# A change to a kernel

A Trainium2 kernel in raw Bass. Each change is traced through the code before it is run; then its result is given, and at the end why.

## The kernel

This version passes the check below. Parts that the changes do not touch are left out, as marked.

~~~python
from contextlib import ExitStack
import concourse.bass as bass
from concourse import mybir
P = 128
WIN = 64
TILES = 4
GE = P * TILES
HEADS, HD = 8, 16
RAD, SPH, HID = 64, 32, 256
EPS = 1e-5
AVG_NEIGHBORS = 16.0
UNROLL = 4
FIRST, LAST = 3, 2
DEG_UNROLL = 2
CHUNK = 4
# ... lines 16 to 22 left out
class Step:
# ... lines 24 to 35 left out
    def slot(self, k):
        return self.c % k
    def round(self, k):
        per_pass = (self.total - self.slot(k) + k - 1) // k
        return self.p * per_pass + self.i * (self.unroll // k) + self.c // k
# ... lines 41 to 44 left out
class MlpSemaphores:
    def __init__(self, sem, sems, w):
        self.s_x = sems(f"s_x_{w}_", 2)
        self.s_hi = sem(f"s_hi_{w}")
        self.s_lo = sem(f"s_lo_{w}")
# ... lines 50 to 62 left out
def at(eng, value):
    return value if isinstance(value, int) else eng.snap(value)
def ds(start, size):
    return bass.DynSlice(start, size)
def build(nc, x, x_pad, src_idx, src_e, dst_e, dst_row, dst_first, cut_e, rad_t, sph_t, w_l0, b_l0, rad_w0, rad_b0,
          rad_w1, rad_b1, sph_w0, sph_b0, sph_w1, sph_b1, wq, wk, wv, out):
    N, D = x.shape
    NB = x_pad.shape[1]
    NP = NB * P
    G = dst_row.shape[0]
    COLS = G * TILES
    WINDOWS = NP // WIN
# ... lines 75 to 78 left out
    CHUNKS = -(-NB // CHUNK)
    XS_DVE = 0, NB * 3 // 10, NB * 6 // 10
    XS_ACT = NB * 6 // 10, NB * 8 // 10, NB
    HI = NP // WIN
    with ExitStack() as ctx:
        def sb(name, shape, dt=F32):
            return ctx.enter_context(nc.sbuf_tensor(name, shape, dt))
        def sem(name):
            return ctx.enter_context(nc.semaphore(name))
        def sems(name, k):
            return [sem(f"{name}{i}") for i in range(k)]
        first_d = nc.dram_tensor("first_d", (1, PAIRS), F32).ap()
        relrow_d = nc.dram_tensor("relrow_d", (G, GE), BF16).ap()
# ... lines 92 to 106 stand in the diff
        prod = sb("prod", [P, 2, TILES * D])
        w_sb = sb("w_sb", [P, 2, TILES * D])
        msg = sb("msg", [P, 2, TILES, D])
        red = sb("red", [P, 2, TILES, HEADS])
        alpha = sb("alpha", [P, 2, TILES, HEADS])
        rel0 = sb("rel0", [P, COLS])
        rel = sb("rel", [P, COLS])
        cut = sb("cut", [P, COLS])
        relrow0 = sb("relrow0", [PAIRS, 2, GE])
        relrow = sb("relrow", [PAIRS, 2, GE], BF16)
# ... lines 117 to 120 left out
        iota_win = sb("iota_win", [P, WIN])
        iota_part = sb("iota_part", [P, 1])
# ... lines 123 to 126 left out
        dinv = sb("dinv", [P, NB])
        deg = sb("deg", [P, NB])
        w_l0_sb = sb("w_l0_sb", [P, D])
        b_l0_sb = sb("b_l0_sb", [P, D])
        wqkv = sb("wqkv", [P, 3 * D])
        w0_raw = sb("w0_raw", [P, 2, HID])
        w0_hi = sb("w0_hi", [P, 2, HID], F32R)
        w0_lo = sb("w0_lo", [P, 2, HID], F32R)
        b0 = sb("b0", [P, 4])
        w1 = sb("w1", [P, 4, D])
        b1_row = sb("b1_row", [1, 3, D])
        b1_parts = sb("b1_parts", [1, 3, TILES * D], BF16)
        b1_bf = sb("b1_bf", [3, TILES * D], BF16)
# ... lines 140 to 145 stand in the diff
        dig_i = sb("dig_i", [P, 2, COLS], I32)
        dig = sb("dig", [P, 2, DEG_STEPS * DEG_COLS], BF16)
        iota_dig = sb("iota_dig", [P, WIN, DEG_COLS], BF16)
        iota_tmp = sb("iota_tmp", [P, WIN, DEG_COLS])
        lo_hot = sb("lo_hot", [P, 2, WIN, DEG_COLS], BF16)
        hi_hot = sb("hi_hot", [P, 2, HI, DEG_COLS], BF16)
        dst_ei = sb("dst_ei", [P, COLS], I32)
        dst_rowi = sb("dst_rowi", [PAIRS, 2, GE], I32)
# ... lines 154 to 161 stand in the diff
        hid_ps = bank[0:4]
        w_ps = bank[4]
        q_ps = bank[5:7]
        sum_ps = bank[7]
        sum1_ps = bank[5:7]
        s_dst = sem("s_dst")
        s_src = sem("s_src")
        s_wts = sem("s_wts")
        s_const = sem("s_const")
        s_first = sem("s_first")
# ... lines 172 to 181 left out
        s_pass1 = sem("s_pass1")
        s_idx1 = sems("s_idx1_", 4)
        s_gath1 = sems("s_gath1_", 4)
        s_hot1 = sem("s_hot1")
        s_sum1 = sem("s_sum1")
        s_acc1 = sem("s_acc1")
        s_conv = sem("s_conv")
        s_row = sem("s_row")
        s_bn = sem("s_bn")
        s_mv = sem("s_mv")
# ... lines 192 to 204 stand in the diff
        s_relrow = sem("s_relrow")
        s_idx2 = sems("s_idx2_", 4)
        s_gath2 = sems("s_gath2_", 4)
        s_rr = sems("s_rr", 2)
        s_qw = sems("s_qw", 2)
        mlp1, mlp2 = MlpSemaphores(sem, sems, 1), MlpSemaphores(sem, sems, 2)
        s_wcopy = sem("s_wcopy")
        s_wstore = sems("s_wstore", 2)
        s_wload = sems("s_wload", 2)
        s_hott = sem("s_hott")
# ... lines 215 to 221 left out
        s_acc2 = sem("s_acc2")
        s_ftr = sem("s_ftr")
        s_frow = sem("s_frow")
        s_fbn = sem("s_fbn")
        s_fmv = sem("s_fmv")
        s_fvar = sem("s_fvar")
        s_fstd = sem("s_fstd")
        s_finv = sem("s_finv")
        s_fshift = sem("s_fshift")
# ... lines 231 to 237 stand in the diff
        @block.sync
        def _(sp):
            sp.dma_start(src_i[:, :], src_e).then_inc(s_src, 16)
            sp.dma_start(base_i[:, :], dst_first).then_inc(s_dst, 16)
            sp.dma_start(dst_ei[:, :], dst_e).then_inc(s_dst, 16)
            sp.dma_start(dst_rowi[:, :, :], dst_row.rearrange("(p j) e -> p j e", j=2)).then_inc(s_dst, 16)
            sp.dma_start(x_raw, x_pad).then_inc(s_wts, 16)
            sp.dma_start(cut[:, :], cut_e).then_inc(s_wts, 16)
            sp.dma_start(w_l0_sb[:, :], w_l0).then_inc(s_wts, 16)
            sp.dma_start(b_l0_sb[:, :], b_l0.partition_broadcast(P)).then_inc(s_wts, 16)
            for j, w in enumerate((wq, wk, wv)):
                sp.dma_start(wqkv[:, j * D:(j + 1) * D], w).then_inc(s_wts, 16)
# ... lines 250 to 253 left out
            for j, b in enumerate((rad_b0, sph_b0)):
                sp.dma_start(b0[:, 2 * j:2 * j + 2], b.rearrange("(c p) -> p c", p=P),
                             allow_slow_non_contiguous=True).then_inc(s_wts, 16)
            for j, w in enumerate((rad_w1, sph_w1)):
                sp.dma_start(w1[:, 2 * j:2 * j + 2, :], w.rearrange("(c p) f -> p c f", p=P)).then_inc(s_wts, 16)
            for j, b in enumerate((rad_b1, sph_b1)):
                sp.dma_start(b1_row[0:1, j, :], b.rearrange("(o f) -> o f", o=1)).then_inc(s_wts, 16)
            sp.wait_ge(s_set, SET.first)
            sp.dma_start(first_d, base_f[0:1, :]).then_inc(s_first, 16)
            sp.wait_ge(s_first, 16)
            sp.dma_start(base_f[:, :], first_d[0, :].partition_broadcast(P)).then_inc(s_firstb, 16)
# ... lines 265 to 276 left out
            def load_features(s, mlp, odd):
                edge = at(sp, (s.n * 2 + odd) * GE)
                if not s.before(2):
                    sp.wait_ge(mlp.s_lo, (s - 2).tick + 1)
                sp.dma_start(xraw[:, s.slot(2), 0, :], rad_t[:, ds(edge, GE)]).then_inc(mlp.s_x[s.slot(2)], 16)
                for j in range(2):
                    sp.dma_start(xraw[j * SPH:(j + 1) * SPH, s.slot(2), 1, :],
                                 sph_t[:, ds(edge, GE)]).then_inc(mlp.s_x[s.slot(2)], 16)
            def load_idx(s, s_idx, s_gath):
                first = at(sp, s.n * 2)
                if not s.before(4):
                    for j in range(2):
                        sp.wait_ge(s_gath[2 * s.slot(2) + j], ((s - 4).round(2) + 1) * 16 * TILES)
                sp.dma_start(idx[:, s.slot(4), :].rearrange("p (j t) -> p j t", j=2),
                             src_idx[:, ds(first, 2), :]).then_inc(s_idx[s.slot(4)], 16)
            def store_weights(s):
                row = at(sp, s.n * P)
                sp.wait_ge(s_wcopy, s.tick + 1)
                sp.dma_start(w_d[ds(row, P), :],
                             w_sb[:, s.slot(2), :]).then_inc(s_wstore[s.slot(2)], 16)
# ... lines 297 to 302 left out
                    store_weights(s - 2)
                    store_weights(s - 1)
                    store_weights(s)
            with sp.Fori(0, n_pass) as p:
                run_steps(sp, PAIRS, sweep1, p)
                sp.wait_ge(s_acc1, p * PAIRS + PAIRS)
                sp.sem_inc(s_sp_pass, 1)
                for j in range(2):
                    sp.wait_ge(s_wstore[j], (p + 1) * 16 * ((PAIRS + 1 - j) // 2))
# ... lines 312 to 323 stand in the diff
                load_features(s, mlp2, 1)
                row, first = at(sp, s.n * P), at(sp, s.n * 2)
# ... lines 326 to 339 stand in the diff
                             w_d[ds(row, P), :]).then_inc(s_wload[a], 16)
            with sp.Fori(0, n_pass) as p:
                sp.wait_ge(s_pass2, p * 4 + 3)
                sp.dma_start(relrow_d.rearrange("(p j) e -> p j e", j=2), relrow[:, :, :]).then_inc(s_relrow, 16)
                sp.wait_ge(s_relrow, p * 16 + 16)
                run_steps(sp, PAIRS, sweep2, p)
                sp.wait_ge(s_acc2, p * PAIRS + PAIRS)
                sp.sem_inc(s_sp_pass, 1)
            for c in range(CHUNKS):
                sp.wait_ge(s_fnorm, blocks(c)[-1] + 1)
                full = [b for b in blocks(c) if (b + 1) * P <= N]
                if full:
                    sp.dma_start(out[full[0] * P:(full[-1] + 1) * P, :].rearrange("(b p) f -> p b f", p=P),
                                 nodes[:, full[0]:full[-1] + 1, :]).then_inc(s_out, 16)
            if N % P:
                sp.dma_start(out[N // P * P:N, :], nodes[0:N % P, N // P, :]).then_inc(s_out, 16)
            sp.wait_ge(s_out, 16 * (-(-(N // P) // CHUNK) + (1 if N % P else 0)))
        @block.gpsimd
        def _(pool):
            pool.iota(iota_tmp[:, :, :], [[1, WIN], [0, DEG_COLS]], base=0, channel_multiplier=0,
                      allow_small_or_imprecise_dtypes=True).then_inc(s_const, 1)
# ... lines 361 to 372 stand in the diff
            done = [0]
            def step(ins):
                done[0] += 1
                ins.then_inc(s_set, 1)
                return done[0]
            def step_wait(v):
                pool.wait_ge(s_set, v)
            pool.wait_ge(s_dst, 48)
            v = step(pool.tensor_copy(base_f[0:1, :], base_i[:, :]))
            assert v == SET.first, v
# ... lines 383 to 388 left out
            v = step(pool.tensor_tensor(rel[:, :].rearrange("p (g t) -> p g t", t=2 * TILES),
                                        dst_f[:, :].rearrange("p (g t) -> p g t", t=2 * TILES),
                                        base_f[:, :].unsqueeze(2).to_broadcast([P, PAIRS, 2 * TILES]), ALU.subtract))
# ... lines 392 to 395 left out
            for part in range(3):
                step_wait(v)
                v = step(pool.tensor_copy(b1_parts[:, part, :].rearrange("p (t f) -> p t f", t=TILES),
                                          b1_row[:, 2:3, :].to_broadcast([1, TILES, D])))
                if part < 2:
                    step_wait(v)
                    v = step(pool.tensor_tensor(b1_row[:, 2, :], b1_row[:, 2, :], b1_parts[:, part, 0:D], ALU.subtract))
# ... lines 403 to 406 left out
            v = step(pool.tensor_tensor(w0_lo[:, :, :], w0_raw[:, :, :], w0_hi[:, :, :].bitcast(F32), ALU.subtract))
            step_wait(v)
            for j in (1, 3):
                v = step(pool.tensor_tensor(w0_hi[j * SPH:(j + 1) * SPH, 1, :], w0_raw[j * SPH:(j + 1) * SPH, 1, :],
                                            w0_hi[j * SPH:(j + 1) * SPH, 1, :].bitcast(F32), ALU.subtract))
                step_wait(v)
            step(pool.tensor_scalar(wqkv[:, 0:D], wqkv[:, 0:D], 1.0 / (HD ** 0.5 * AVG_NEIGHBORS), None, ALU.mult))
            v = step(pool.tensor_tensor(nodes[:, :, :], x_raw, b_l0_sb[:, :].unsqueeze(1).to_broadcast([P, NB, D]),
# ... lines 415 to 419 left out
            def gather(s, s_idx, s_gath, used, table, width):
                pool.wait_ge(s_idx[s.slot(4)], s.round(4) * 16 + 16)
                for j in range(2):
                    k = 2 * s.slot(2) + j
# ... lines 424 to 426 left out
                    for t in range(TILES):
                        pool.indirect_dma_start(gath[:, k, t * width:(t + 1) * width], None, table,
                                                bass.IndirectOffsetOnAxis(ap=idx[:, s.slot(4), j * TILES + t:j * TILES + t + 1], axis=0)
                                                ).then_inc(s_gath[k], 16)
            def used1(s, j):
                return s_sum1, s.tick + 1
            def used2(s, j):
                return s_msg, s.tick * 2 + j + 1
            with pool.Fori(0, n_pass) as p:
                run_steps(pool, PAIRS, lambda s: gather(s, s_idx1, s_gath1, used1, xs_d, D), p)
# ... lines 437 to 444 stand in the diff
        @block.scalar
        def _(act):
            act.wait_ge(s_pre, PRE.deg)
            act.activation(dinv[:, :], dinv[:, :], ACT.Sqrt).then_inc(s_degp, 1)
            act.wait_ge(s_wts, WEIGHTS)
            act.wait_ge(s_pre, PRE.dinv)
            for b in range(XS_ACT[0], NB):
                act.activation(xs_sb[:, b, :], x_raw[:, b, :], ACT.Copy, scale=dinv[:, b:b + 1]).then_inc(s_xsa, 1)
            act.wait_ge(s_set, SET.all)
            act.wait_ge(s_xsa, NB - XS_ACT[0])
            act.wait_ge(s_pre, PRE.passes)
            n_pass = passes(act)
            def split_hi(s, mlp):
                act.wait_ge(mlp.s_x[s.slot(2)], (s.round(2) + 1) * 48)
                if not s.before(2):
                    act.wait_ge(mlp.s_l1, ((s - 2).tick + 1) * 4)
                act.activation(xsplit[0:RAD, s.slot(2), :, :], xraw[:, s.slot(2), :, :], ACT.Copy).then_inc(mlp.s_hi, 1)
            def silu(s, mlp):
                for c in range(4):
# ... lines 464 to 466 left out
                    act.activation(hid[:, s.slot(2), c, :], hid_ps[c][:, :], ACT.Silu,
                                   bias=b0[:, c:c + 1]).then_inc(mlp.s_silu, 1)
# ... lines 469 to 477 left out
            def sweep1(s):
                activate(s, mlp1)
                act.wait_ge(mlp1.s_w, s.tick + 1)
                if not s.before(2):
                    act.wait_ge(s_wstore[s.slot(2)], ((s - 2).round(2) + 1) * 16)
                act.activation(w_sb[:, s.slot(2), :], w_ps[:, :], ACT.Copy).then_inc(s_wcopy, 1)
            with act.Fori(0, n_pass) as p:
                run_steps(act, PAIRS, sweep1, p)
                for j in range(2):
                    act.wait_ge(s_wstore[j], (p + 1) * 16 * ((PAIRS + 1 - j) // 2))
                act.wait_ge(s_acc1, p * PAIRS + PAIRS)
            def root(c, s_var, s_std):
# ... lines 490 to 525 stand in the diff
        def _(pe):
            def count(s):
                b = s.slot(2)
                pe.wait_ge(s_hot, s.n + 1)
                for t in range(DEG_COLS):
                    one = isinstance(s.n, int)
                    mm = pe.matmul(bank[1][0:WIN, 0:HI], lo_hot[:, b, :, t], hi_hot[:, b, :, t],
                                   start=(one and s.n == 0 and t == 0),
                                   stop=(one and s.n == DEG_STEPS - 1 and t == DEG_COLS - 1),
# ... lines 535 to 541 stand in the diff
            n_pass = passes(pe)
            pe.wait_ge(s_wts, WEIGHTS)
            pe.wait_ge(s_set, SET.all)
            pe.wait_ge(s_b1, 16)
            def layer1(s, mlp):
                b = s.slot(2)
                pe.wait_ge(mlp.s_lo, s.tick + 1)
                for c in range(4):
                    if not s.before(1):
                        pe.wait_ge(mlp.s_silu, (s - 1).tick * 4 + c + 1)
                    m, cols = c // 2, slice((c % 2) * P, (c % 2) * P + P)
                    mm = pe.matmul(hid_ps[c][:, :], w0_hi[:, m, cols], xsplit[:, b, m, :], start=True, stop=(m == 1))
                    if m == 0:
                        mm = pe.matmul(hid_ps[c][:, :], w0_lo[:, m, cols], xsplit[:, b, m, :], start=False, stop=True)
                    mm.then_inc(mlp.s_l1, 1)
            def layer2(s, mlp, s_read, per_step):
                b = s.slot(2)
                if not s.before(1):
                    pe.wait_ge(s_read, s.tick * per_step)
                pe.matmul(w_ps[:, :], ones_bf[:, :], b1_bf[:, :], start=True, stop=False, skip_group_check=True)
                for c in range(4):
                    pe.wait_ge(mlp.s_silu, s.tick * 4 + c + 1)
                    for t in range(TILES):
                        mm = pe.matmul(w_ps[:, t * D:(t + 1) * D], hid[:, b, c, t * P:(t + 1) * P], w1[:, c, :],
                                       start=False, stop=(c == 3), skip_group_check=True)
                mm.then_inc(mlp.s_w, 1)
            def sum1(s):
                b = s.slot(2)
# ... lines 570 to 572 left out
                for j in range(2):
                    k = 2 * b + j
                    pe.wait_ge(s_gath1[k], (s.round(2) + 1) * 16 * TILES)
                    for t in range(TILES):
                        mm = pe.matmul(sum1_ps[b][:, 0:WIN], gath[:, k, t * D:(t + 1) * D],
                                       onehot[:, b, j * TILES + t, :], start=(j == 0 and t == 0),
                                       stop=(j == 1 and t == TILES - 1))
                mm.then_inc(s_sum1, 1)
# ... lines 581 to 591 left out
            def convolve(c):
                if c >= 2:
                    pe.wait_ge(s_row, blocks(c - 2)[-1] + 1)
                for b in blocks(c):
                    at = b % CHUNK * D
                    mm = pe.matmul(bank[c % 2][:, at:at + D], acc[:, b * P:(b + 1) * P], w_l0_sb[:, :],
                                   start=True, stop=True, skip_group_check=True)
                mm.then_inc(s_conv, 1)
            def transpose(c):
                if c >= 2:
                    pe.wait_ge(s_trc, c - 1)
                for b in blocks(c):
                    pe.wait_ge(s_norm, b + 1)
                    at = b % CHUNK * P
                    mm = pe.transpose(bank[2 + c % 2][:, at:at + P], nodes[:, b, :], ident[:, :])
# ... lines 607 to 618 stand in the diff
                if c + 2 < CHUNKS:
                    convolve(c + 2)
                transpose(c)
# ... lines 622 to 637 stand in the diff
                if j == 0 and not s.before(1):
                    pe.wait_ge(s_acc2, s.tick)
                for t in range(TILES):
                    mm = pe.matmul(sum_ps[:, 0:WIN], msg[:, j, t, :], onehot[:, s.slot(2), j * TILES + t, :],
                                   start=(j == 0 and t == 0), stop=(j == 1 and t == TILES - 1),
                                   skip_group_check=True)
                mm.then_inc(s_sum2, 1)
            def sweep2(s):
                if s.before(1):
                    layer1(s, mlp2)
# ... lines 648 to 664 left out
            for c in range(CHUNKS):
                if c >= 2:
                    pe.wait_ge(s_frow, c - 1)
                for b in blocks(c):
                    at = b % CHUNK * P
                    mm = pe.transpose(bank[c % 2][:, at:at + P], acc[:, b * P:(b + 1) * P], ident[:, :])
                mm.then_inc(s_ftr, 1)
        @block.vector
        def _(dve):
# ... lines 674 to 684 left out
            dve.wait_ge(s_const, 2)
            pre(dve.tensor_copy(iota_dig[:, :, :], iota_tmp[:, :, :]))
            dve.wait_ge(s_src, 16)
            pre(dve.tensor_scalar(dig_i[:, 0, :], src_i[:, :], WIN - 1, None, ALU.bitwise_and))
            v = pre(dve.tensor_scalar(dig_i[:, 1, :], src_i[:, :], WIN.bit_length() - 1, None, ALU.logical_shift_right))
# ... lines 690 to 692 left out
            def hots(s):
                b = s.slot(2)
                if not s.before(2):
                    dve.wait_ge(s_degmm, (s - 2).n + 1)
                for j, (hot, w) in enumerate(((lo_hot, WIN), (hi_hot, HI))):
                    digits = dig[:, j, ds(s.n * DEG_COLS, DEG_COLS)].unsqueeze(1).to_broadcast([P, w, DEG_COLS])
# ... lines 699 to 702 left out
            by_half = bank[1][0:WIN, 0:HI].rearrange("p (b h) -> p h b", h=2)
            pre(dve.tensor_copy(deg[0:WIN, :], by_half[:, 0, :]))
            v = pre(dve.tensor_copy(deg[WIN:P, :], by_half[:, 1, :]))
# ... lines 706 to 714 left out
            v = pre(dve.scalar_tensor_tensor(out=dinv[:, :], in0=deg[:, :], scalar=0.5, in1=dinv[:, :],
                                             op0=ALU.is_gt, op1=ALU.mult))
# ... lines 717 to 719 left out
            for j in range(2):
                own = slice(XS_DVE[j], XS_DVE[j + 1])
                v = pre(dve.tensor_tensor(xs_sb[:, own, :], x_raw[:, own, :],
                                          dinv[:, own].unsqueeze(2).to_broadcast([P, own.stop - own.start, D]),
                                          ALU.mult))
                assert v == PRE.xs + j, v
            v = pre(dve.tensor_scalar(small[:, 0:1], small[:, 0:1], WIN - 0.5, None, ALU.is_gt))
# ... lines 727 to 729 left out
            assert v == PRE.viol, v
            dve.wait_ge(s_viol, 1)
            v = pre(dve.tensor_scalar(small[:, 3:4], bank[0][:, 0:1], 0.5, None, ALU.is_lt))
            pre_wait(v)
            v = pre(dve.tensor_scalar(passes_i[:, :], small[0:1, 3:4], float(1 - WINDOWS), float(WINDOWS),
                                      ALU.mult, ALU.add))
            assert v == PRE.passes, v
            v = pre(dve.tensor_scalar(base_f[:, :], base_f[:, :], small[:, 3:4], None, ALU.mult))
            v_rb = pre(dve.tensor_scalar(small[0:PAIRS, 4:5], relrow0[:, 0, 0:1], small[0:PAIRS, 3:4], None, ALU.mult))
            pre_wait(v)
# ... lines 740 to 746 stand in the diff
            n_pass = passes(dve)
            def start_pass(p, s_pass, rows):
                dve.tensor_scalar(rel[:, :], rel0[:, :], off[:, 0:1], None, ALU.subtract).then_inc(s_pass, 1)
                if rows:
                    dve.tensor_scalar(relrow[:, :, :], relrow0[:, :, :], off[0:PAIRS, 0:1], None,
                                      ALU.subtract).then_inc(s_pass, 1)
                else:
                    dve.tensor_copy(small[:, 6:7], off[:, 0:1]).then_inc(s_pass, 1)
                dve.tensor_scalar(base_i[:, :], base_f[0:1, :], off[0:1, 0:1], None, ALU.add).then_inc(s_pass, 1)
                dve.wait_ge(s_pass, p * 4 + 3)
                dve.tensor_scalar(off[:, :], off[:, :], float(WIN), None, ALU.add).then_inc(s_pass, 1)
                dve.wait_ge(s_pass, p * 4 + 4)
            def one_hot(s):
                at = rel[:, ds(s.n * 2 * TILES, 2 * TILES)].unsqueeze(2).to_broadcast([P, 2 * TILES, WIN])
                nodes_in = iota_win[:, :].unsqueeze(1).to_broadcast([P, 2 * TILES, WIN])
                return dve.tensor_tensor(onehot[:, s.slot(2), :, :], at, nodes_in, ALU.is_equal)
            def split_lo(s, mlp):
                dve.wait_ge(mlp.s_hi, s.tick + 1)
                dve.tensor_tensor(xsplit[RAD:P, s.slot(2), :, :], xraw[:, s.slot(2), :, :],
                                  xsplit[0:RAD, s.slot(2), :, :].bitcast(F32), ALU.subtract).then_inc(mlp.s_lo, 1)
            bases = [None] * UNROLL
            def load_base(s):
                if isinstance(s.n, int):
                    bases[0] = dve.value_load(base_i[0:1, s.n - 1:s.n], min_val=0, max_val=NP - 1)
                elif s.c == FIRST:
                    _, bases[:] = nc.values_load_multi_w_load_instructions(
                        base_i[0:1, ds(s.n - 1, UNROLL)], engines=[mybir.EngineType.DVE], min_val=0, max_val=NP - 1,
# ... lines 774 to 776 left out
            def add_window(s, ps, value, s_sum, s_acc):
# ... lines 778 to 780 left out
                here = acc[:, ds(bases[0], WIN)]
                dve.tensor_tensor(here, here, ps[:, 0:WIN], ALU.add).then_inc(s_acc, 1)
            def sweep1(s):
# ... lines 784 to 793 left out
                if not s.before(1):
                    add_window(s - 1, sum1_ps[(s - 1).slot(2)], s.tick, s_sum1, s_acc1)
                if not s.is_last(2):
                    split_lo(s + 2, mlp1)
                if s.is_last():
                    load_base(s + 1)
                    add_window(s, sum1_ps[s.slot(2)], s.tick + 1, s_sum1, s_acc1)
# ... lines 801 to 804 left out
            def statistics(c, row, s_row, rows_done, s_bn, s_mv):
                own = blocks(c)
                for b in range(own[0], own[-1] + 3):
                    if b in own:
                        row(b)
                    if b - 1 in own:
                        dve.wait_ge(s_row, rows_done(b - 1))
                        dve.bn_stats(stats[:, b - 1, :], nodes[:, b - 1, :]).then_inc(s_bn, 1)
                    if b - 2 in own:
                        dve.wait_ge(s_bn, b - 1)
                        dve.bn_aggr(meanvar[:, b - 2, :], stats[:, b - 2, :]).then_inc(s_mv, 1)
            def variance(c, s_mv, s_var):
                own = slice(blocks(c)[0], blocks(c)[-1] + 1)
                dve.wait_ge(s_mv, own.stop)
                dve.tensor_scalar(rstd[:, own], meanvar[:, own, 1], EPS, None, ALU.add).then_inc(s_var, 1)
            def inverse(c, s_std, s_inv):
                own = slice(blocks(c)[0], blocks(c)[-1] + 1)
                dve.wait_ge(s_std, c + 1)
                dve.reciprocal(rstd[:, own], rstd[:, own]).then_inc(s_inv, 1)
            def layer0_row(b):
                if b % CHUNK == 0:
                    dve.wait_ge(s_conv, b // CHUNK + 1)
                at = b % CHUNK * D
# ... lines 828 to 851 stand in the diff
                def times_k(j):
                    dve.wait_ge(s_gath2[2 * s.slot(2) + j], (s.round(2) + 1) * 16 * TILES)
                    dve.wait_ge(s_q, s.tick * 2 + j + 1)
                    dve.tensor_tensor(prod[:, j, :].rearrange("p (t f) -> p t f", t=TILES), kv[j][:, :, 0, :],
                                      q_ps[j][:, :].rearrange("p (t f) -> p t f", t=TILES), ALU.mult).then_inc(s_qk, 1)
                def times_w(j):
                    dve.wait_ge(s_qk, s.tick * 2 + j + 1)
                    if j == 0:
                        dve.wait_ge(s_wload[s.slot(2)], (s.round(2) + 1) * 16)
                        w = w_sb[:, s.slot(2), :]
# ... lines 862 to 864 left out
                    dve.tensor_tensor(prod[:, j, :], prod[:, j, :], w, ALU.mult).then_inc(s_qkw, 1)
# ... lines 866 to 869 left out
                def times_cutoff(j):
                    weight = cut[:, ds(s.n * 2 * TILES + j * TILES, TILES)].unsqueeze(2).to_broadcast([P, TILES, HEADS])
                    dve.wait_ge(s_red, s.tick * 2 + j + 1)
                    dve.tensor_tensor(alpha[:, j, :, :], red[:, j, :, :], weight, ALU.mult).then_inc(s_al, 1)
                def message(j):
                    a = alpha[:, j, :, :].unsqueeze(3).to_broadcast([P, TILES, HEADS, HD])
                    dve.wait_ge(s_al, s.tick * 2 + j + 1)
                    dve.tensor_tensor(msg[:, j, :, :].rearrange("p t (h d) -> p t h d", d=HD),
                                      kv[j][:, :, 1, :].rearrange("p t (h d) -> p t h d", d=HD), a,
                                      ALU.mult).then_inc(s_msg, 1)
# ... lines 880 to 910 left out
            pre_wait(v_off)
            dve.wait_ge(s_clear, 1)
            with dve.Fori(0, n_pass) as p:
                start_pass(p, s_pass2, True)
                run_steps(dve, PAIRS, sweep2, p)
                dve.wait_ge(s_acc2, p * PAIRS + PAIRS)
            def layer1_row(b):
                if b % CHUNK == 0:
                    c = b // CHUNK
# ... lines 920 to 937 stand in the diff
    xs = 12
    viol = 15
    passes = 17
class SET:
    first = 1
    rel = 4
    b1 = 10
    all = 16
def _pad(a, n, fill):
# ... lines 947 to 950 left out
def kernel(**inputs):
# ... lines 952 to 956 left out
    groups = -(-e // GE)
    groups += groups % 2
    ep, nb = groups * GE, -(-n // P)
# ... lines 960 to 963 left out
    arrays = {
# ... lines 965 to 969 left out
        "dst_row": dst.reshape(groups, GE),
        "dst_first": np.ascontiguousarray(dst.reshape(-1, 2 * GE)[:, 0]).reshape(1, -1),
# ... lines 972 to 981 left out
    args = {k: nc.dram_tensor(f"in_{k}", v.shape, mybir.dt.from_np(v.dtype), kind="ExternalInput").ap()
            for k, v in arrays.items()}
    args["out"] = nc.dram_tensor("out_0", a["x"].shape, F32, kind="ExternalOutput").ap()
# ... lines 985 to 987 left out
~~~

## The check

Each version is built for the chip and then run in the instruction-level simulator with its race detector on. The run must end, and the outputs must be finite and agree with the reference within bounds. A version can fail by a data race, a semaphore race, a deadlock, NaN or inf, wrong values, a read of memory that it has not written, or a refusal by the build. The simulator fills memory that was never written with NaN and refuses most reads of bytes that still belong to an earlier tile.

## Change 1, to the kernel above

~~~diff
--- before.py
+++ after.py
@@ -92,15 +92,15 @@
         xs_d = nc.dram_tensor("xs_d", (NP, D), F32).ap()
         kv_d = nc.dram_tensor("kv_d", (NP, 2 * D), F32).ap()
         w_d = nc.dram_tensor("w_d", (PAIRS * P, TILES * D), F32).ap()
-        q_d = nc.dram_tensor("q_d", (NP + WIN, D), F32).ap()
+        q_d = nc.dram_tensor("q_d", (3, NP + WIN, D), BF16).ap()
         acc = sb("acc", [P, NP + WIN])
         nodes = sb("nodes", [P, NB, D])
         gath = sb("gath", [P, 4, TILES * 2 * D])
         idx = sb("idx", [P, 4, 2 * TILES], I32)
         onehot = sb("onehot", [P, 2, 2 * TILES, WIN])
-        onehot_t = sb("onehot_t", [WIN, 2, GE])
-        relrow_sb = sb("relrow_sb", [WIN, 4, GE], BF16)
-        qwin = sb("qwin", [WIN, 2, D])
+        onehot_t = sb("onehot_t", [P, 2, GE], BF16)
+        relrow_sb = sb("relrow_sb", [P, 4, GE], BF16)
+        qwin = sb("qwin", [P, 2, 2, D], BF16)
         xraw = sb("xraw", [RAD, 2, 2, GE])
         xsplit = sb("xsplit", [P, 2, 2, GE], F32R)
         hid = sb("hid", [P, 2, 4, GE])
@@ -140,6 +140,8 @@
         x_t = sb("x_t", [P, 2, CHUNK * P])
         stats = sb("stats", [P, NB, 6])
         shift = sb("shift", [P, NB])
+        q_parts = sb("q_parts", [P, 2, 3, CHUNK * D], BF16)
+        q_rest = sb("q_rest", [P, CHUNK * D])
         meanvar = sb("meanvar", [P, NB, 2])
         rstd = sb("rstd", [P, NB])
         src_i = sb("src_i", [P, COLS], I32)
@@ -154,8 +156,7 @@
         dst_f = sb("dst_f", [P, COLS])
         xs_sb = gath[:, :, :].rearrange("p a b -> p (a b)")[:, 0:NB * D].rearrange("p (b f) -> p b f", b=NB)
         x_raw = hid[:, :, :, :].rearrange("p a b c -> p (a b c)")[:, 0:NB * D].rearrange("p (b f) -> p b f", b=NB)
-        qkv = gath[:, :, :].rearrange("p (a c) w -> p a (c w)", a=2)[:, :, 0:CHUNK * 3 * D].rearrange(
-            "p a (b f) -> p a b f", b=CHUNK)
+        kv_out = gath[:, :, :].rearrange("p c (b f) -> p c b f", b=CHUNK)
         def blocks(c):
             return range(CHUNK * c, min(NB, CHUNK * (c + 1)))
         bank = [ctx.enter_context(nc.psum_tensor(f"bank{i}", [P, 512], F32)) for i in range(8)]
@@ -192,13 +193,20 @@
         s_var = sem("s_var")
         s_std = sem("s_std")
         s_inv = sem("s_inv")
+        s_shift = sem("s_shift")
         s_norm = sem("s_norm")
         s_clear = sem("s_clear")
         s_tr = sem("s_tr")
         s_trc = sem("s_trc")
+        s_projq = sem("s_projq")
+        s_hi = sem("s_hi")
+        s_rest = sem("s_rest")
+        s_mid = sem("s_mid")
+        s_lo = sem("s_lo")
+        s_qt = sems("s_qt", 2)
         s_proj = sem("s_proj")
         s_projc = sem("s_projc")
-        s_table = sems("s_table", 2)
+        s_kvt = sems("s_kvt", 4)
         s_go = sem("s_go")
         s_sp_pass = sem("s_sp_pass")
         s_pass2 = sem("s_pass2")
@@ -231,7 +239,8 @@
         s_fnorm = sem("s_fnorm")
         s_out = sem("s_out")
         WEIGHTS = 16 * 19
-        TABLES = [32 * ((CHUNKS + 1) // 2) + 16, 32 * (CHUNKS // 2)]
+        def chunks_in(slot, k):
+            return len(range(slot, CHUNKS, k))
         block = ctx.enter_context(nc.Block())
         def passes(eng):
             return eng.value_load(passes_i[0:1, 0:1], min_val=1, max_val=WINDOWS)
@@ -312,12 +321,17 @@
                     sp.sem_inc(s_sp_pass, 1)
             for c in range(CHUNKS):
                 n, rows = len(blocks(c)), slice(blocks(c)[0] * P, (blocks(c)[-1] + 1) * P)
-                sp.wait_ge(s_projc, blocks(c)[-1] + 1)
+                sp.wait_ge(s_projc, blocks(c)[-1] // 2 + 1)
                 sp.dma_start(kv_d[rows, :].rearrange("(b p) f -> p b f", p=P),
-                             qkv[:, c % 2, 0:n, D:3 * D]).then_inc(s_table[c % 2], 16)
-                sp.dma_start(q_d[rows, :].rearrange("(b p) f -> p b f", p=P),
-                             qkv[:, c % 2, 0:n, 0:D]).then_inc(s_table[c % 2], 16)
-            sp.dma_start(q_d[NP:NP + WIN, :], qkv[0:WIN, (CHUNKS - 1) % 2, 0, 0:D]).then_inc(s_table[0], 16)
+                             kv_out[:, c % 4, 0:n, :]).then_inc(s_kvt[c % 4], 16)
+                sp.wait_ge(s_lo, c + 1)
+                for part in range(3):
+                    sp.dma_start(q_d[part, rows, :].rearrange("(b p) f -> p b f", p=P),
+                                 q_parts[:, c % 2, part, 0:n * D].rearrange("p (b f) -> p b f", f=D)
+                                 ).then_inc(s_qt[c % 2], 16)
+                    if c == 1:
+                        sp.dma_start(q_d[part, NP:NP + WIN, :],
+                                     q_parts[0:WIN, 1, part, 0:D]).then_inc(s_qt[1], 16)
             def sweep2(s):
                 a, h = s.slot(2), slice(2 * s.slot(2), 2 * s.slot(2) + 2)
                 load_idx(s, s_idx2, s_gath2)
@@ -326,14 +340,15 @@
                 if not s.before(2):
                     sp.wait_ge(s_hott, (s - 2).tick * 2 + 2)
                 sp.dma_start(relrow_sb[:, h, :],
-                             relrow_d[ds(first, 2), :].partition_broadcast(WIN)).then_inc(s_rr[a], 16)
+                             relrow_d[ds(first, 2), :].partition_broadcast(P)).then_inc(s_rr[a], 16)
                 base = sp.value_load(base_i[0:1, ds(s.n, 1)], min_val=0, max_val=NP - 1)
                 if not s.before(2):
                     sp.wait_ge(s_q, (s - 2).tick * 2 + 2)
                 if s.before(1):
                     for j in range(2):
-                        sp.wait_ge(s_table[j], TABLES[j])
-                sp.dma_start(qwin[:, a, :], q_d[ds(base, WIN), :]).then_inc(s_qw[a], 16)
+                        sp.wait_ge(s_qt[j], 48 * (chunks_in(j, 2) + j))
+                for part, to in enumerate((qwin[0:WIN, a, 0, :], qwin[WIN:2 * WIN, a, 0, :], qwin[0:WIN, a, 1, :])):
+                    sp.dma_start(to, q_d[part, ds(base, WIN), :]).then_inc(s_qw[a], 16)
                 if not s.before(2):
                     sp.wait_ge(s_qkw, (s - 2).tick * 2 + 1)
                 sp.dma_start(w_sb[:, a, :],
@@ -361,12 +376,15 @@
             pool.memset(dig[:, :, COLS:DEG_STEPS * DEG_COLS], 255.0).then_inc(s_const, 1)
             pool.iota(iota_win[:, :], [[1, WIN]], base=0, channel_multiplier=0,
                       allow_small_or_imprecise_dtypes=True).then_inc(s_const, 1)
-            pool.iota(iota_part[:, :], [[0, 1]], base=0, channel_multiplier=1,
-                      allow_small_or_imprecise_dtypes=True).then_inc(s_const, 1)
+            pool.wait_ge(s_const, 3)
+            for j in range(P // WIN):
+                pool.iota(iota_part[j * WIN:(j + 1) * WIN, :], [[0, 1]], base=0, channel_multiplier=1,
+                          allow_small_or_imprecise_dtypes=True).then_inc(s_const, 1)
+            pool.wait_ge(s_const, 5)
             pool.memset(ones[:, :], 1.0).then_inc(s_const, 1)
             pool.memset(ones_bf[:, :], 1.0).then_inc(s_const, 1)
             pool.memset(ident[:, :], 0.0).then_inc(s_const, 1)
-            pool.wait_ge(s_const, 7)
+            pool.wait_ge(s_const, 8)
             pool.affine_select(out=ident[:, :], in_=ident[:, :], compare_op=ALU.not_equal, fill=1.0, base=0,
                                pattern=[[-1, P]], channel_multiplier=1).then_inc(s_const, 1)
             pool.memset(acc[:, :], 0.0).then_inc(s_const, 1)
@@ -437,8 +455,8 @@
                 pool.wait_ge(s_acc1, p * PAIRS + PAIRS)
             pool.wait_ge(s_conv, CHUNKS)
             pool.memset(acc[:, :], 0.0).then_inc(s_clear, 1)
-            for j in range(2):
-                pool.wait_ge(s_table[j], TABLES[j])
+            for j in range(4):
+                pool.wait_ge(s_kvt[j], 16 * chunks_in(j, 4))
             with pool.Fori(0, n_pass) as p:
                 run_steps(pool, PAIRS, lambda s: gather(s, s_idx2, s_gath2, used2, kv_d, 2 * D), p)
                 pool.wait_ge(s_acc2, p * PAIRS + PAIRS)
@@ -490,36 +508,57 @@
                 act.wait_ge(s_var, c + 1)
                 r = rstd[:, blocks(c)[0]:blocks(c)[-1] + 1]
                 act.activation(r, r, ACT.Sqrt).then_inc(s_std, 1)
-            root(0, s_var, s_std)
-            root(1, s_var, s_std)
-            def copy_projections(c):
-                if c >= 2:
-                    act.wait_ge(s_table[c % 2], c // 2 * 32)
+            def scaled(c, s_shift, s_norm):
+                act.wait_ge(s_shift, c + 1)
                 for b in blocks(c):
-                    act.wait_ge(s_proj, b + 1)
-                    act.activation(qkv[:, c % 2, b % CHUNK, :], bank[4 + b % 4][:, 0:3 * D],
-                                   ACT.Copy).then_inc(s_projc, 1)
-            for c in range(CHUNKS):
+                    act.activation(nodes[:, b, :], nodes[:, b, :], ACT.Identity, bias=shift[:, b:b + 1],
+                                   scale=rstd[:, b:b + 1]).then_inc(s_norm, 1)
+            def copy_transposes(c):
                 act.wait_ge(s_tr, c + 1)
                 if c >= 2:
                     act.wait_ge(s_proj, blocks(c - 2)[-1] + 1)
                 cols = slice(0, len(blocks(c)) * P)
                 act.activation(x_t[:, c % 2, cols], bank[2 + c % 2][:, cols], ACT.Copy).then_inc(s_trc, 1)
+            def q_hi(c):
+                cols = slice(0, len(blocks(c)) * D)
+                act.wait_ge(s_projq, c + 1)
+                if c >= 2:
+                    act.wait_ge(s_qt[c % 2], 48 * (c // 2 + c % 2))
+                act.activation(q_parts[:, c % 2, 0, cols], bank[4 + c % 2][:, cols], ACT.Copy).then_inc(s_hi, 1)
+            def q_mid(c):
+                cols = slice(0, len(blocks(c)) * D)
+                act.wait_ge(s_rest, c + 1)
+                act.activation(q_parts[:, c % 2, 1, cols], q_rest[:, cols], ACT.Copy).then_inc(s_mid, 1)
+            def copy_kv(c):
+                if c >= 4:
+                    act.wait_ge(s_kvt[c % 4], c // 4 * 16)
+                for b in blocks(c)[::2]:
+                    n = min(2, NB - b)
+                    act.wait_ge(s_proj, b + n)
+                    act.activation(kv_out[:, c % 4, b % CHUNK:b % CHUNK + n, :].rearrange("p b f -> p (b f)"),
+                                   bank[6 + b // 2 % 2][:, 0:n * 2 * D], ACT.Copy).then_inc(s_projc, 1)
+            root(0, s_var, s_std)
+            root(1, s_var, s_std)
+            scaled(0, s_shift, s_norm)
+            for c in range(CHUNKS + 1):
+                if c < CHUNKS:
+                    copy_transposes(c)
                 if c >= 1:
-                    copy_projections(c - 1)
+                    q_hi(c - 1)
+                if c + 1 < CHUNKS:
+                    scaled(c + 1, s_shift, s_norm)
+                if c >= 1:
+                    copy_kv(c - 1)
+                    q_mid(c - 1)
                 if c + 2 < CHUNKS:
                     root(c + 2, s_var, s_std)
-            copy_projections(CHUNKS - 1)
             with act.Fori(0, n_pass) as p:
                 run_steps(act, PAIRS, lambda s: activate(s, mlp2), p)
                 act.wait_ge(s_acc2, p * PAIRS + PAIRS)
             root(0, s_fvar, s_fstd)
             root(1, s_fvar, s_fstd)
             for c in range(CHUNKS):
-                act.wait_ge(s_fshift, c + 1)
-                for b in blocks(c):
-                    act.activation(nodes[:, b, :], nodes[:, b, :], ACT.Identity, bias=shift[:, b:b + 1],
-                                   scale=rstd[:, b:b + 1]).then_inc(s_fnorm, 1)
+                scaled(c, s_fshift, s_fnorm)
                 if c + 2 < CHUNKS:
                     root(c + 2, s_fvar, s_fstd)
         @block.tensor
@@ -535,7 +574,7 @@
                                    skip_group_check=True)
                 mm.then_inc(s_degmm, 1)
             run_steps(pe, DEG_STEPS, count, unroll=DEG_UNROLL)
-            pe.wait_ge(s_const, 8)
+            pe.wait_ge(s_const, 9)
             pe.wait_ge(s_pre, PRE.viol)
             pe.matmul(bank[0][:, 0:1], ones[:, :], small[:, 2:3], start=True, stop=True).then_inc(s_viol, 1)
             pe.wait_ge(s_pre, PRE.passes)
@@ -607,12 +646,19 @@
                 mm.then_inc(s_tr, 1)
             def project(c):
                 pe.wait_ge(s_trc, c + 1)
+                if c >= 2:
+                    pe.wait_ge(s_rest, c - 1)
                 for b in blocks(c):
-                    if b >= 4:
-                        pe.wait_ge(s_projc, b - 3)
                     at = b % CHUNK * P
-                    pe.matmul(bank[4 + b % 4][:, 0:3 * D], x_t[:, c % 2, at:at + P], wqkv[:, :],
-                              start=True, stop=True).then_inc(s_proj, 1)
+                    mm = pe.matmul(bank[4 + c % 2][:, at:at + D], x_t[:, c % 2, at:at + P], wqkv[:, 0:D],
+                                   start=True, stop=True, skip_group_check=True)
+                mm.then_inc(s_projq, 1)
+                for b in blocks(c):
+                    if b >= 4 and b % 2 == 0:
+                        pe.wait_ge(s_projc, b // 2 - 1)
+                    at, to = b % CHUNK * P, b % 2 * 2 * D
+                    pe.matmul(bank[6 + b // 2 % 2][:, to:to + 2 * D], x_t[:, c % 2, at:at + P], wqkv[:, D:3 * D],
+                              start=True, stop=True, skip_group_check=True).then_inc(s_proj, 1)
             convolve(0)
             convolve(1)
             for c in range(CHUNKS):
@@ -622,16 +668,19 @@
                 if c >= 1:
                     project(c - 1)
             project(CHUNKS - 1)
-            pe.wait_ge(s_projc, NB)
+            pe.wait_ge(s_projc, (NB + 1) // 2)
             def expand_q(s, j):
                 pe.wait_ge(s_hott, s.tick * 2 + j + 1)
                 if j == 0:
-                    pe.wait_ge(s_qw[s.slot(2)], (s.round(2) + 1) * 16)
+                    pe.wait_ge(s_qw[s.slot(2)], (s.round(2) + 1) * 48)
                 if not s.before(1):
                     pe.wait_ge(s_qk, (s - 1).tick * 2 + j + 1)
                 for t in range(TILES):
-                    mm = pe.matmul(q_ps[j][:, t * D:(t + 1) * D], onehot_t[:, j, t * P:(t + 1) * P],
-                                   qwin[:, s.slot(2), :], start=True, stop=True, skip_group_check=True)
+                    to, edges = q_ps[j][:, t * D:(t + 1) * D], slice(t * P, (t + 1) * P)
+                    pe.matmul(to, onehot_t[:, j, edges], qwin[:, s.slot(2), 0, :], start=True, stop=False,
+                              skip_group_check=True)
+                    mm = pe.matmul(to, onehot_t[0:WIN, j, edges], qwin[0:WIN, s.slot(2), 1, :], start=False, stop=True,
+                                   skip_group_check=True)
                 mm.then_inc(s_q, 1)
             def sum2(s, j):
                 pe.wait_ge(s_msg, s.tick * 2 + j + 1)
@@ -740,7 +789,7 @@
             pre(dve.tensor_tensor(by_pair(rel0[:, :]), by_pair(dst_f[:, :]), pair_bcast(base_f[:, :]), ALU.subtract))
             pre_wait(v_rb)
             pre(dve.tensor_scalar(relrow0[:, :, :], relrow0[:, :, :], small[0:PAIRS, 4:5], None, ALU.subtract))
-            dve.wait_ge(s_const, 9)
+            dve.wait_ge(s_const, 10)
             dve.wait_ge(s_set, SET.all)
             v = pre(dve.memset(off[:, :], 0.0))
             pre_wait(v)
@@ -828,24 +877,40 @@
                 dve.scalar_tensor_tensor(out=nodes[:, b, :], in0=bank[b // CHUNK % 2][:, at:at + D],
                                          scalar=dinv[:, b:b + 1], in1=nodes[:, b, :],
                                          op0=ALU.mult, op1=ALU.add).then_inc(s_row, 1)
-            def normalise(c):
+            def scale_and_shift(c, s_std, s_inv, s_shift):
+                own = slice(blocks(c)[0], blocks(c)[-1] + 1)
                 inverse(c, s_std, s_inv)
                 dve.wait_ge(s_inv, c + 1)
-                for b in blocks(c):
-                    dve.tensor_scalar(nodes[:, b, :], nodes[:, b, :], meanvar[:, b, 0:1], rstd[:, b:b + 1],
-                                      ALU.subtract, ALU.mult).then_inc(s_norm, 1)
-            for c in range(CHUNKS):
+                dve.scalar_tensor_tensor(out=shift[:, own], in0=meanvar[:, own, 0], scalar=-1.0, in1=rstd[:, own],
+                                         op0=ALU.mult, op1=ALU.mult).then_inc(s_shift, 1)
+            def split_q(c):
+                cols = slice(0, len(blocks(c)) * D)
+                dve.wait_ge(s_hi, c + 1)
+                if c >= 1:
+                    dve.wait_ge(s_lo, c)
+                dve.tensor_tensor(q_rest[:, cols], bank[4 + c % 2][:, cols], q_parts[:, c % 2, 0, cols],
+                                  ALU.subtract).then_inc(s_rest, 1)
+                dve.wait_ge(s_mid, c + 1)
+                dve.tensor_tensor(q_parts[:, c % 2, 2, cols], q_rest[:, cols], q_parts[:, c % 2, 1, cols],
+                                  ALU.subtract).then_inc(s_lo, 1)
+            for c in range(2):
                 statistics(c, layer0_row, s_row, lambda b: b + 1, s_bn, s_mv)
                 variance(c, s_mv, s_var)
+            scale_and_shift(0, s_std, s_inv, s_shift)
+            for c in range(CHUNKS + 1):
+                if c + 2 < CHUNKS:
+                    statistics(c + 2, layer0_row, s_row, lambda b: b + 1, s_bn, s_mv)
+                    variance(c + 2, s_mv, s_var)
+                if c + 1 < CHUNKS:
+                    scale_and_shift(c + 1, s_std, s_inv, s_shift)
                 if c >= 1:
-                    normalise(c - 1)
-            normalise(CHUNKS - 1)
+                    split_q(c - 1)
             v_off = pre(dve.memset(off[:, :], 0.0))
             def one_hot_t(s, j):
                 dve.wait_ge(s_rr[s.slot(2)], (s.round(2) + 1) * 16)
                 if not s.before(1):
                     dve.wait_ge(s_q, (s - 1).tick * 2 + j + 1)
-                dve.tensor_scalar(onehot_t[:, j, :], relrow_sb[:, 2 * s.slot(2) + j, :], iota_part[0:WIN, :], None,
+                dve.tensor_scalar(onehot_t[:, j, :], relrow_sb[:, 2 * s.slot(2) + j, :], iota_part[:, :], None,
                                   ALU.is_equal).then_inc(s_hott, 1)
             def sweep2(s):
                 kv = [gath[:, 2 * s.slot(2) + j, :].rearrange("p (t c f) -> p t c f", t=TILES, c=2) for j in range(2)]
@@ -920,18 +985,12 @@
                     rows = nodes[:, b:blocks(c)[-1] + 1, :].rearrange("p b f -> p (b f)")
                     dve.wait_ge(s_ftr, c + 1)
                     dve.tensor_tensor(rows, rows, bank[c % 2][:, 0:len(blocks(c)) * D], ALU.add).then_inc(s_frow, 1)
-            def scale_and_shift(c):
-                own = slice(blocks(c)[0], blocks(c)[-1] + 1)
-                inverse(c, s_fstd, s_finv)
-                dve.wait_ge(s_finv, c + 1)
-                dve.scalar_tensor_tensor(out=shift[:, own], in0=meanvar[:, own, 0], scalar=-1.0, in1=rstd[:, own],
-                                         op0=ALU.mult, op1=ALU.mult).then_inc(s_fshift, 1)
             for c in range(CHUNKS):
                 statistics(c, layer1_row, s_frow, lambda b: b // CHUNK + 1, s_fbn, s_fmv)
                 variance(c, s_fmv, s_fvar)
                 if c >= 1:
-                    scale_and_shift(c - 1)
-            scale_and_shift(CHUNKS - 1)
+                    scale_and_shift(c - 1, s_fstd, s_finv, s_fshift)
+            scale_and_shift(CHUNKS - 1, s_fstd, s_finv, s_fshift)
 class PRE:
     deg = 7
     dinv = 11
~~~

### Trace

1. Hunks in order.
 - Buffers: `q_d` becomes three bf16 planes. `onehot_t`, `relrow_sb` and `qwin` go to 128 partitions, `q_parts` and `q_rest` are new, and `kv_out` replaces `qkv` over `gath`.
 - Semaphores: `s_shift`, `s_projq`, `s_hi`, `s_rest`, `s_mid`, `s_lo`, `s_qt[2]`, `s_kvt[4]` are new; `s_table` goes.
 - SP: table stores, `relrow_sb` load, three `qwin` loads.
 - Pool: `iota_part` in two halves, `s_const` one higher, `s_kvt` waits.
 - ACT: `scaled`, `copy_transposes`, `q_hi`, `q_mid`, `copy_kv`, loop order.
 - PE: `s_const` 9, `project` into banks 4-5 and 6-7, `expand_q` in two matmuls.
 - DVE: `scale_and_shift`, `split_q`, loop order, `one_hot_t`.

2. `s_const`. Pool gives `iota_tmp` 1, `dig` 2, `iota_win` 3, the two `iota_part` halves 4 and 5, `ones` 6, `ones_bf` 7, `ident` 8, `affine_select` 9, `acc` 10. The waits are 8 before the select, 9 on PE, 10 on DVE. All printed waits move by one, matching the one added increment. Both halves of `iota_part` hold 0..63, and DVE's wait on 10 precedes `one_hot_t`.

3. Shapes. D = 8*16 = 128. A `gath` slot is 4*2*128 = 1024 floats, which `kv_out` splits as 4 blocks of 256. In `project`, q of block b goes to columns (b%4)*128, filling 512 floats, one bank. K and V go to `to` = 0 or 256, width 256, also within a bank. `q_parts` columns are b%4*128, as the store's `(b f)` view expects. Growth per partition: 6144 + 2048 for the new buffers, minus 2048 from `onehot_t`, `qwin` unchanged at 1024, so 6144 bytes. The total cannot be formed, since NB, G and DEG_COLS are not printed.

4. Can a chunk's q bank be overwritten early? Chunk 2 reuses bank 4: PE waits `s_rest >= 1`. `s_rest` 1 is DVE's subtract of chunk 0, which waited `s_hi >= 1`, ACT's read. Both readers are finished. Chunk 0 itself finds bank 4 used by pass 1 as `w_ps`; PE waits `s_trc`, which ACT raises only after its pass 1 waits on `s_wstore` and `s_acc1`. Banks 5 and 6 (`sum1_ps`) are covered by `s_acc1` likewise.

5. K/V banks. Pair b//2 uses bank 6 + b//2%2. At b=4 PE waits `s_projc >= 1` (pair 0 copied), at b=6 it waits 2, at b=8 it waits 3. ACT reads only after `s_proj >= b + n`, both halves written. The second half's `start=True` clears bits, not data, by the Trainium skill's PSUM page, so the first half survives. An odd NB leaves a last pair with n=1; SP's `blocks(c)[-1] // 2 + 1` gives the same total as PE's `(NB + 1) // 2`.

6. `q_parts` and `q_rest`. `q_hi(2)` waits `s_qt[0] >= 48`: chunk 0's three stores. `q_hi(3)` waits 48*(1+1)=96 on slot 1: chunk 1's three plus three for rows NP..NP+63. `q_hi(4)` waits 96 on slot 0. No later store can meet an earlier wait, since SP issues chunk c+2 only after `s_lo`, behind that same `q_hi`. `q_rest` is single: `split_q(c)` follows `s_lo >= c`, and the DVE wait on `s_mid` already covered ACT's read. SP waits `s_lo >= c+1`, which implies hi and mid are written.

7. Final table waits. `48 * (chunks_in(j, 2) + j)`: with seven chunks slot 0 gets 4*48=192, slot 1 gets 3*48+48=192; both agree. `s_kvt` slots give 16 per chunk, and `copy_kv(4)` waits 16 on slot 0. Pool waits all four before gathers overwrite `gath`.

8. Does the new order deadlock? PE: conv 0, 1; c=0: conv 2, transpose 0; c=1: conv 3, transpose 1, project 0; c=2: conv 4, transpose 2, project 1. DVE: statistics 0, 1, scale 0; c=0: statistics 2, scale 1; c=1: statistics 3, scale 2, split 0. ACT: root 0, 1, scaled 0; c=0: transposes 0, scaled 1, root 2; c=1: transposes 1, `q_hi` 0, scaled 2, kv 0, mid 0, root 3.
 - DVE's scale 2 needs root 2, at the end of ACT's c=0, which needs variance 2, from DVE's c=0. This holds.
 - Split 0 needs `q_hi` 0, which needs project 0, behind conv 3 (rows of chunk 1) and transpose 1 (scaled 1). Both are earlier.
 - ACT's scaled 2 needs scale 2, which DVE issues before split 0.
 - PE's project 1 at b=4 needs kv 0, which needs only project 0 and scaled 2.
 - Middle trip c=3: project 2 waits `s_rest >= 1` and `s_projc`, from ACT's c=1 and c=2; `q_hi(2)` waits SP's chunk 0 stores, which need kv 0 and `s_lo` 1.
 - Last trip: project of the last chunk follows the PE loop, and ACT and DVE take it at c=CHUNKS.
 No cycle appears.

9. Normalisation. `shift` = -mean*rstd; ACT computes nodes*rstd + shift. `s_shift` follows `s_inv`, `s_std`, `s_var`, `s_mv`, `s_bn`, so ACT's in-place write of `nodes` comes after the `bn_stats` read. PE's transposes wait `s_norm >= b+1`, now from ACT alone. The final pass passes `s_fstd, s_finv, s_fshift` and `s_fnorm` consistently.

10. `x_t` reuse: ACT waits the last `s_proj` of chunk c-2. The q matmuls read `x_t` earlier on PE; the Trainium skill's TensorE page states matmuls complete in program order, so that count covers them.

11. Sweep 2 reuses bank 4 as `w_ps` and 5, 6 as `q_ps`, yet PE's closing wait is only `s_projc`. Could DVE still be reading bank 4 or 5 in its last `split_q`? PE's first `layer1` waits `mlp2.s_lo`, raised by DVE after `split_q` has waited `s_mid`, itself after `s_rest`. `expand_q` waits `s_hott`, also a later DVE instruction. Closed on the chain, although the direct wait is absent.

12. `expand_q`. Rows 0-63 of `qwin[:, a, 0]` hold hi, rows 64-127 mid, and `qwin[0:WIN, a, 1]` lo. The 128-row `onehot_t` repeats one selection in both halves, so the first matmul gives hi+mid and the second adds lo with `start=False` on bits just set. The next t's `start=True` clears the bank's bits, but earlier columns need no more accumulation. The never-written half `qwin[WIN:, a, 1]` is not read. `s_qw` counts 48 per step; the refill waits `s_q` of step s-2, so increments of two steps on a slot do not overlap. Three bf16 parts carry about fp32's precision.

13. Operand legality: bf16 on both sides of the matmuls, no casting DMA, bf16 outputs written to SBUF only, at most one PSUM input in `split_q`. Row bound: base <= NP-1 and 64 rows end inside NP+64, and the tail rows are stored in all three planes.

14. The riskiest access is the reuse of banks 4 and 5 in sweep 2, closed by `dve.wait_ge(s_mid, c + 1)` before DVE signals `mlp2.s_lo` and `s_hott`. Every other suspicion closes on printed counts; the remaining doubt is the unformed space total and left-out waits. The version is expected to pass.

Verdict before the run: it passes the check (chance of passing: 84 in 100).

### Result

The version passed the check.

## Why change 1 passed

A near version failed with a data race:

~~~text
RaceCondition: Serialization hazard (Pool instruction with Q7 core 4 writing SBUF partitions 64-79 then Pool instruction with Q7 core 0 writing SBUF partitions 64-79): the earlier instruction is Pool instruction #8 and engine Pool is only synchronized with Pool instructions through #4 when the current instruction issues; two Q7 cores both reading, or both writing, the same 16 SBUF partitions at the same time can corrupt data and hang the Pool engine (seen on trn2 hardware). Make the Pool engine wait for the earlier instruction's completion before it issues the current one.
Earlier instruction:
[cut]
~~~

From that version to this one (the hunks that bear on the fault; 4 others are left out):

~~~diff
--- before.py
+++ after.py
@@ -377,7 +377,9 @@
             pool.iota(iota_win[:, :], [[1, WIN]], base=0, channel_multiplier=0,
                       allow_small_or_imprecise_dtypes=True).then_inc(s_const, 1)
+            pool.wait_ge(s_const, 3)
             for j in range(P // WIN):
                 pool.iota(iota_part[j * WIN:(j + 1) * WIN, :], [[0, 1]], base=0, channel_multiplier=1,
                           allow_small_or_imprecise_dtypes=True).then_inc(s_const, 1)
+            pool.wait_ge(s_const, 5)
             pool.memset(ones[:, :], 1.0).then_inc(s_const, 1)
             pool.memset(ones_bf[:, :], 1.0).then_inc(s_const, 1)
~~~

The place most easily broken is the Pool constant setup. `iota_part` is now written by two iotas, and the second starts at partition 64. Counted from that start, its Q7 core 0 writes partitions 64-79. The full-height instructions before and after it start at 0, so there core 4 writes 64-79.

Nothing makes one core wait for another across consecutive Pool instructions, as the Trainium skill's GPSIMD page warns. The rule that decides the case is in the message: two cores must not both write the same 16 partitions at once, and Pool must wait for the earlier completion.

`pool.wait_ge(s_const, 3)` holds until `iota_tmp`, the `dig` memset and `iota_win` have finished, and no other increments can make that 3. `pool.wait_ge(s_const, 5)` holds the `ones` memset until both halves are done. The halves need no wait between them: they write 0-63 and 64-127.

The near version lacked both waits. Its message, core 4 then core 0 on 64-79, fits a start-0 instruction followed by the `j = 1` iota; the earlier one is likely `iota_win`, since the message gives only #8. The reverse pair, the `j = 1` iota then `ones`, was not run alone. Four other hunks differ too and are not printed; the message names only Pool instructions.

On a chip. No chip run of this version is shown, and a pass in the simulator leaves that open.

The trace in hindsight. The forecast was right, but no step reached the place that decides it. Step 2 checked `s_const` counts and never asked which Q7 cores write 64-79; step 14 named banks 4 and 5 as riskiest instead.

Step 2 is false in "All printed waits move by one": `dve.wait_ge(s_const, 2)` stays at 2, and the waits on 3 and 5 are new and missing from its list.

Step 8 is false in "`s_rest >= 1` and `s_projc`, from ACT's c=1 and c=2": `s_rest` 1 comes from DVE's `split_q(0)`, and the `s_projc` values 3 and 4 for chunk 2 come from ACT's c=2 alone.

The pass settles the space doubt of step 3 for the build. Step 3 could form no total because shapes were left out.

To carry over. When a Pool write is split so that a part starts at another partition, count the Q7 cores from that start and check for a completion wait or an explicit drain between it and each earlier or later Pool instruction, next to it or not, that writes the same 16 partitions through a different core.
